# A change to a kernel

A Trainium2 kernel in raw Bass. Each change is traced through the code before it is run; then its result is given, and at the end why.

## The inputs

From the reference program:

~~~python
kernel_name = 'mk_xattn_ffn_d2_seqx_r8_65f710'
~~~

The reference program's inputs, by name, type and shape:

~~~text
x: float32 [64, 128, 128]
ctx_1024: float32 [64, 77, 128]
L0_xattn_Wq: float32 [128, 128]
L0_xattn_bq: float32 [128]
L0_xattn_Wk: float32 [128, 128]
L0_xattn_bk: float32 [128]
L0_xattn_Wv: float32 [128, 128]
L0_xattn_bv: float32 [128]
L0_xattn_Wo: float32 [128, 128]
L0_xattn_bo: float32 [128]
L0_ffn_norm1_w: float32 [128]
L0_ffn_norm2_w: float32 [128]
L0_ffn_Wq: float32 [128, 128]
L0_ffn_Wdkv: float32 [64, 128]
L0_ffn_Wuk: float32 [128, 64]
L0_ffn_Wuv: float32 [128, 64]
L0_ffn_Wo: float32 [128, 128]
L0_ffn_ln_g: float32 [64]
L0_ffn_ln_b: float32 [64]
L0_ffn_gate_w: float32 [4, 128]
L0_ffn_gate_b: float32 [4]
L0_ffn_W1: float32 [4, 512, 128]
L0_ffn_b1: float32 [4, 512]
L0_ffn_W2: float32 [4, 128, 512]
L0_ffn_b2: float32 [4, 128]
L1_xattn_Wq: float32 [128, 512]
L1_xattn_Wk: float32 [128, 512]
L1_xattn_Wv: float32 [128, 512]
L1_xattn_Wo: float32 [512, 128]
L1_xattn_bo: float32 [128]
L1_ffn_router_w: float32 [8, 128]
L1_ffn_expert_w1: float32 [8, 512, 128]
L1_ffn_expert_w2: float32 [8, 128, 512]
~~~

## The kernel

This version passes the check below. Parts that the changes do not touch are left out, as marked.

~~~python
import numpy as np
from contextlib import ExitStack
import concourse.bass as bass
from concourse import mybir
F32 = mybir.dt.float32
F16 = mybir.dt.float16
BF16 = mybir.dt.bfloat16
U16 = mybir.dt.uint16
I32 = mybir.dt.int32
ALU = mybir.AluOpType
ACT = mybir.ActivationFunctionType
AX = mybir.AxisListType
P = 128
D = 128
NB = 64
KC = 77
GB = 4
NG = NB // GB
# ... lines 19 to 25 left out
LAT = 64
# ... lines 27 to 31 left out
SPLIT_COLS = [
    ("ctx", NB * KC),
    ("a_q", D), ("a_k", D), ("a_v", D), ("a_o", D), ("a_bo", D),
    ("m_q", D), ("m_qs", D), ("m_kv", LAT), ("m_k", D), ("m_ks", D), ("m_v", D), ("m_o", D),
# ... lines 36 to 51 left out
def lin(g, mult, add=0):
    i, c = g
    return mult * c + add if i is None else i * (2 * mult) + (mult * c + add)
def shift(g, by):
    return g[0], g[1] + by
def is_first(g):
    return g[0] is None and g[1] == 0
# ... lines 59 to 66 left out
def lin2(h, mult, add=0):
    i, k = h
    return mult * k + add if i is None else i * mult + (mult * k + add)
def groups(engine, body, width=2):
    for c in range(4):
        body((None, c), c % 2, True, True)
    with engine.Fori(2, (NG - width) // 2, width // 2) as i:
        for c in range(width):
            body((i, c), c % 2, True, True)
    for c in range(NG - width, NG):
        body((None, c), c % 2, c + 1 < NG, c + 2 < NG)
# ... lines 78 to 83 left out
def product(pe, out, left, right, first=True, last=True, check=True):
# ... lines 85 to 89 left out
def load_and_split(nc, c, src, pairs):
    n, STAGES = NSPLIT // CH, 4
    hi, lo = c["parts"].hi, c["parts"].lo
    with ExitStack() as ctx:
# ... lines 94 to 112 left out
        def _(dve):
            dve.memset(c["Ks"][:].bitcast(F32), 0.0).then_inc(zeroed, 1)
            dve.memset(c["ng"][:].bitcast(F32), 0.0).then_inc(zeroed, 1)
            for k in range(n):
                dve.wait_ge(hi_done, k + 1)
                dve.tensor_tensor(lo[:, k * CH:(k + 1) * CH], stage[:, k % STAGES, :], hi[:, k * CH:(k + 1) * CH],
                                  ALU.subtract).then_inc(lo_done, 1)
# ... lines 120 to 124 left out
def narrow_attention(nc, c, X, Y, latent):
    W, SM = c["parts"], c["small"]
    NK = P if latent else KC
    tag = "m" if latent else "a"
    USES = 8 if latent else 4
    SENT = 3 * HQ + 3
    with ExitStack() as ctx:
# ... lines 132 to 151 left out
        if latent:
# ... lines 153 to 155 left out
            lstats, laggr = sb("lstats", [P, GB, 6], F32), sb("laggr", [P, GB, 2], F32)
            lvar, lrstd = sb("lvar", [P, GB], F32), sb("lrstd", [P, GB], F32)
            latn = xn[:, :, 0:LAT]
            lt = xn[0:LAT, :, :].rearrange("p b d -> p (b d)")
            lh, ll = sb("lh", [LAT, TG], F16), sb("ll", [LAT, TG], F16)
# ... lines 161 to 164 left out
        pP = pb("pP", [P, 512])
# ... lines 166 to 170 left out
        used, hi_made, evac = sem("used"), sem("hi_made"), sem("evac")
        rope_sum, rope_lo = sem("rope_sum"), sem("rope_lo")
        lat_st, lat_agg, lat_rstd, lat_lo = sem("lat_st"), sem("lat_agg"), sem("lat_rstd"), sem("lat_lo")
        sent = sem("sent")
        m_ready, m_max, neg, mt_ready, mt_kept = (sem("m_ready"), sem("m_max"), sem("neg"), sem("mt_ready"),
                                                  sem("mt_kept"))
        s_ready, exp_done, pv_ready, os_kept = sem("s_ready"), sem("exp_done"), sem("pv_ready"), sem("os_kept")
        t1_ready, rec_done, on_done, t2_ready = sem("t1_ready"), sem("rec_done"), sem("on_done"), sem("t2_ready")
        oh_done, ol_done, wo_ready, res_done = sem("oh_done"), sem("ol_done"), sem("wo_ready"), sem("res_done")
# ... lines 180 to 206 stand in the diff
            return None if is_first(g) else (shift(g, -1), b - by + GB)
        def walk(engine, begin, step, finish):
            begin()
            groups(engine, lambda g, p, nxt, nxt2: [step(g, p, b, nxt, nxt2) for b in range(GB)])
# ... lines 211 to 218 stand in the diff
        def stack(engine, g, p, what):
            if what == "q":
                engine.wait_ge(rope_lo, lin(g, 2, 1)) if latent else engine.wait_ge(evac, use(g, "q") + 1)
            else:
                engine.wait_ge(rope_lo, lin(g, 2, 2)) if latent else engine.wait_ge(evac, use(g, "k") + 1)
            settle(engine, c)
            wait(engine, s_ready, lin(g, 2 * GB, -2 * GB))
# ... lines 226 to 233 left out
        def _(pe):
            pe.wait_ge(zeroed, 3)
            def project(what, g, p):
                u = use(g, what)
                wait(pe, evac, u)
                if what == "x":
                    pe.wait_ge(rms_r if latent else x_norm, lin(g, GB, GB))
                    for b in range(GB):
                        mm = pe.transpose(pP[:, b * P:(b + 1) * P], xn[:, b, :], c["ident"][:])
                elif what in ("q", "qs"):
                    wait(pe, evac, use(g, "x") + 1)
                    mm = product(pe, pP[:, :TG], W.of(f"{tag}_{what}", 0, D), (xh[:], xl[:]))
                elif what in ("k", "ks") and not latent:
                    mm = product(pe, pP[:, :GB * KC], W.of("a_k", 0, D), W.of("ctx", lin(g, GB * KC), GB * KC))
                elif what in ("k", "ks"):
                    pe.wait_ge(lat_lo, lin(g, 1, 1))
                    mm = product(pe, pP[:, :TG], W.of(f"m_{what}", 0, D, LAT), (lh[:], ll[:]))
                elif what == "v":
                    for b in range(GB):
                        if latent:
                            s = slice(b * P, (b + 1) * P)
                            mm = product(pe, pP[:, s], (lh[:, s], ll[:, s]), W.of("m_v", 0, D, LAT))
                        else:
                            mm = product(pe, pP[:KC, b * P:(b + 1) * P], W.of("ctx", lin(g, GB * KC, b * KC), KC),
                                         W.of("a_v", 0, D))
                elif what == "lat":
                    wait(pe, evac, use(g, "x") + 1)
                    for b in range(GB):
                        s = slice(b * P, (b + 1) * P)
                        mm = product(pe, pP[:, b * LAT:(b + 1) * LAT], (xh[:, s], xl[:, s]), W.of("m_kv", 0, LAT))
                elif what == "latT":
                    settle(pe, c)
                    for b in range(GB):
                        mm = pe.transpose(pP[:LAT, b * P:(b + 1) * P], latn[:, b, :], c["ident"][:])
                mm.then_inc(used, 1)
            def maxima(p, b, half, g):
# ... lines 270 to 272 left out
                if latent:
# ... lines 274 to 278 left out
                for n in range(HQ):
                    for o in range(2):
                        s, hg = slice(64 * o, 64 * o + 64), 2 * half + n // 2
                        mm = pe.matmul(pM[:, 4 * o + n, :NK], Qs[s, p, hg, n % 2, b * P:(b + 1) * P],
                                       Ks[s, p, hg, b * NK:(b + 1) * NK], start=not latent, stop=True,
# ... lines 284 to 288 left out
            def scores(g, p, b, half):
                wait(pe, exp_done, lin(g, 2 * GB, 2 * b + half))
                if latent:
# ... lines 292 to 296 left out
                for gg in range(2):
                    for o in range(2):
                        s, hg = slice(64 * o, 64 * o + 64), 2 * half + gg
                        pe.matmul(pS[:NK, 4 * o + 2 * gg:4 * o + 2 * gg + 2, :], Ks[s, p, hg, b * NK:(b + 1) * NK],
                                  Qs[s, p, hg, :, b * P:(b + 1) * P], start=not latent and gg == 0, stop=False,
# ... lines 302 to 310 left out
            def values(g, p, b):
                wait(pe, exp_done, lin(g, 2 * GB, 2 * b + 2))
                wait(pe, os_kept, lin(g, GB, b))
                if b == 0:
                    pe.wait_ge(evac, use(g, "v") + 1)
# ... lines 316 to 330 left out
            def project_output(g, b):
                pe.wait_ge(oh_done, lin(g, GB, b + 1))
                pe.wait_ge(ol_done, lin(g, GB, b + 1))
                if latent:
# ... lines 335 to 341 left out
            def begin():
                for what, k in start:
                    project(what, (None, k), k)
                maxima(0, 0, 0, (None, 0))
                maxima(0, 0, 1, (None, 0))
            def step(g, p, b, nxt, nxt2):
# ... lines 348 to 350 left out
                before = b > 0 or not is_first(g)
                two = earlier(g, b, 2)
                max_transpose(g, p, b)
                what, gw, far = slot(b, 0, g, nxt, nxt2)
                if what:
                    project(what, gw, None)
                if more:
                    maxima(pn, bn, 0, gn)
                if two:
                    turn_output(*two)
                scores(g, p, b, 0)
                if two:
                    project_output(*two)
                if before:
                    values(gp, pp, bp)
# ... lines 366 to 376 stand in the diff
                project_output(g, GB - 2)
                values(g, 1, GB - 1)
                turn_heads(g, GB - 1)
                turn_output(g, GB - 1)
                project_output(g, GB - 1)
            walk(pe, begin, step, finish)
        @block.scalar
        def _(act):
            def part(what, g, p):
                u = use(g, what)
                if what == "x":
                    act.wait_ge(used, u + 1)
                    if latent:
                        act.activation(xh[:], pP[:, :TG], ACT.Copy, scale=SM("n1")).then_inc(hi_made, 1)
                    else:
                        act.activation(xh[:], pP[:, :TG], ACT.Copy).then_inc(hi_made, 1)
                elif what in ("q", "k") and not latent:
                    dst, n = (qh, TG) if what == "q" else (kh, GB * KC)
                    act.wait_ge(used, u + 1)
                    stacked(act, g)
                    act.activation(dst[:, :n], pP[:, :n], ACT.Identity, bias=SM("b" + what)).then_inc(hi_made, 1)
                elif what in ("qs", "ks"):
                    dst = qh if what == "qs" else kh
                    stacked(act, g)
                    act.wait_ge(rope_sum, lin(g, 2, 1 if what == "qs" else 2))
                    act.activation(dst[:], t1[:, int(what == "ks"), :], ACT.Copy).then_inc(hi_made, 1)
                elif what == "v" and latent:
                    act.wait_ge(used, u + 1)
                    wait(act, pv_ready, lin(g, GB, -GB))
                    settle(act, c)
                    for b in range(GB):
                        cp = act.activation(V[:NK, p, b, :, 0:HD],
                                            pP[:NK, b * P:(b + 1) * P].rearrange("k (h d) -> k h d", h=H), ACT.Copy)
                    cp.then_inc(evac, 1)
                elif what == "latT":
                    act.wait_ge(used, u + 1)
                    wait(act, lat_lo, lin(g, 1, 0))
                    settle(act, c)
                    act.activation(lh[:], pP[:LAT, :TG], ACT.Identity, scale=SM("lg", LAT),
                                   bias=SM("lb", LAT)).then_inc(hi_made, 1)
                    act.activation(lt, pP[:LAT, :TG], ACT.Identity, scale=SM("lg", LAT),
                                   bias=SM("lb", LAT)).then_inc(evac, 1)
# ... lines 419 to 425 left out
            def rms_rows(g):
                act.wait_ge(ms_done, lin(g, 1, 1))
                if not is_first(g):
# ... lines 429 to 447 left out
            def output_hi(g, b):
                act.wait_ge(t2_ready, lin(g, GB, b + 1))
                wait(act, wo_ready, lin(g, GB, b))
                if latent:
# ... lines 452 to 454 left out
            def begin():
                act.wait_ge(zeroed, 3)
                if latent:
                    squares((None, 0))
                for what, k in start:
                    if latent and what == "x":
                        if k == 1:
                            squares((None, 1))
                        rms_rows((None, k))
# ... lines 464 to 490 stand in the diff
                keep_heads(g, GB - 1)
                output_hi(g, GB - 1)
            walk(act, begin, step, finish)
        @block.vector
        def _(dve):
            def norm_stats(g):
                for b in range(GB):
# ... lines 498 to 505 left out
            def norm_rows(g):
                dve.wait_ge(ln_rstd, lin(g, 1, 1))
                if not latent:
                    wait(dve, used, use(g, "x") - USES + 1)
                for b in range(GB):
                    n = bass.ds(lin(g, GB, b), 1)
                    dst = Y[:, n, :] if latent else xn[:, b:b + 1, :]
                    dve.tensor_scalar(dst, X[:, n, :], aggr[:, b, 0:1], rstd[:, b:b + 1], ALU.subtract,
                                      ALU.mult).then_inc(x_norm, 1)
            def part(what, g, p):
                u = use(g, what)
                if what == "x":
                    dve.wait_ge(hi_made, hi_count(g, what))
                    if latent:
                        dve.scalar_tensor_tensor(xl[:], pP[:, :TG], SM("n1"), xh[:], ALU.mult,
                                                 ALU.subtract).then_inc(evac, 1)
                    else:
                        dve.tensor_tensor(xl[:], pP[:, :TG], xh[:], ALU.subtract).then_inc(evac, 1)
                elif what in ("q", "k") and not latent:
                    hi, lo, n = (qh, ql, TG) if what == "q" else (kh, kl, GB * KC)
                    dve.wait_ge(hi_made, hi_count(g, what))
                    dve.scalar_tensor_tensor(lo[:, :n], pP[:, :n], SM("b" + what), hi[:, :n], ALU.add,
                                             ALU.subtract).then_inc(evac, 1)
                elif what in ("q", "qs", "k", "ks"):
                    dve.wait_ge(used, u + 1)
                    if what in ("q", "k"):
                        wait(dve, rope_lo, lin(g, 2, -1 if what == "q" else 0))
                    dst, table = (t1, "cos") if what in ("q", "k") else (t2, "sin")
                    dve.tensor_tensor(dst[:, int(what in ("k", "ks")), :].rearrange("p (b t) -> p b t", b=GB),
                                      pP[:, :TG].rearrange("p (b t) -> p b t", b=GB),
                                      c[table][:].rearrange("p (o t) -> p o t", o=1).to_broadcast([P, GB, P]),
                                      ALU.mult).then_inc(evac, 1)
                elif what == "v" and not latent:
                    dve.wait_ge(used, u + 1)
                    wait(dve, pv_ready, lin(g, GB, -GB))
                    for b in range(GB):
                        cp = dve.tensor_copy(V[:NK, p, b, :, 0:HD],
                                             pP[:NK, b * P:(b + 1) * P].rearrange("k (h d) -> k h d", h=H))
                    cp.then_inc(evac, 1)
                elif what == "lat":
                    dve.wait_ge(used, u + 1)
                    for b in range(GB):
                        dve.bn_stats(lstats[:, b, :], pP[:, b * LAT:(b + 1) * LAT]).then_inc(lat_st, 1)
                    for b in range(GB):
# ... lines 550 to 560 stand in the diff
                    wait(dve, neg, lin(g, GB, b))
                dve.tensor_reduce(out=mx[:, 8 * half:8 * half + 8], in_=pM[:, :, :NK], op=ALU.max,
                                  axis=AX.X).then_inc(m_max, 1)
            def negate(g, b):
                dve.wait_ge(m_max, lin(g, 2 * GB, 2 * b + 2))
                wait(dve, mt_ready, lin(g, GB, b))
                dve.tensor_scalar(ng[:, :, 0:2, 0:HQ], mx[:].rearrange("q (h o n) -> q o h n", h=2, o=2), -1.0 / SHIFT, None,
                                  ALU.mult).then_inc(neg, 1)
# ... lines 569 to 583 left out
            def output_lo(g, b):
                dve.wait_ge(oh_done, lin(g, GB, b + 1))
                if latent:
                    dve.tensor_tensor(ol[:], pO[:, :P], oh[:], ALU.subtract).then_inc(ol_done, 1)
                else:
                    dve.scalar_tensor_tensor(ol[:], pO[:, :P], SM("bv"), oh[:], ALU.add,
                                             ALU.subtract).then_inc(ol_done, 1)
            def residual(g, b):
                n = bass.ds(lin(g, GB, b), 1)
                dve.wait_ge(wo_ready, lin(g, GB, b + 1))
                R = Y if latent else X
                dve.tensor_tensor(R[:, n, :], pO[:, :D].rearrange("p (o d) -> p o d", o=1), R[:, n, :],
                                  ALU.add).then_inc(res_done, 1)
            def begin():
                dve.memset(pV[:], 0.0).then_inc(zeroed, 1)
                dve.memset(mx[:], 0.0).then_inc(zeroed, 1)
                dve.memset(var[:], 0.0).then_inc(zeroed, 1)
                dve.wait_ge(zeroed, 3)
                for what, k in start:
                    if what == "x":
# ... lines 604 to 609 stand in the diff
            def step(g, p, b, nxt, nxt2):
                gn, pn, bn = (g, p, b + 1) if b < GB - 1 else (shift(g, 1), 1 - p, 0)
                gp, pp, bp = (g, p, b - 1) if b else (shift(g, -1), 1 - p, GB - 1)
                more = nxt or b < GB - 1
                before = b > 0 or not is_first(g)
                two = earlier(g, b, 2)
                if not latent:
                    keep_max(g, b)
                what, gw, far = slot(b, 0, g, nxt, nxt2)
                if what:
                    part(what, gw, (p + far) % 2)
# ... lines 621 to 623 left out
                    take_max(gn, bn, 0)
                if two:
                    residual(*two)
                if b == 0 and nxt2:
                    norm_stats(shift(g, 2))
                if b == 1 and nxt2:
                    norm_rows(shift(g, 2))
# ... lines 631 to 641 stand in the diff
                residual(g, GB - 2)
                divide(g, GB - 1)
                output_lo(g, GB - 1)
                residual(g, GB - 1)
            walk(dve, begin, step, finish)
        @block.gpsimd
        def _(pool):
# ... lines 649 to 654 left out
            per = 3 if latent else 1
# ... lines 656 to 659 left out
            def row_root(g):
                return lin(g, per, 1) if not latent else own_count(g, "rows")
            def own_count(g, what):
                return lin(g, 3, {"rows": 1, "squares": 2, "lat": 3}[what])
# ... lines 664 to 666 left out
            def latents(g):
                root(g, lambda: pool.wait_ge(lat_agg, lin(g, GB, GB)), own_count(g, "lat"), laggr[:, :, 1], lrstd[:],
                     1.0, LN_EPS, lvar[:], lat_rstd)
            def rope(what, g):
                if what in ("qs", "ks"):
                    k = 0 if what == "qs" else 1
                    hi, lo = (qh, ql) if what == "qs" else (kh, kl)
                    pool.wait_ge(evac, use(g, what) + 1)
# ... lines 675 to 678 left out
                    pool.tensor_tensor(lo[:], t1[:, k, :], hi[:], ALU.subtract).then_inc(rope_lo, 1)
                elif what == "latT":
                    pool.wait_ge(evac, use(g, what) + 1)
                    pool.wait_ge(hi_made, hi_count(g, what))
                    pool.tensor_tensor(ll[:], lt, lh[:], ALU.subtract).then_inc(lat_lo, 1)
                elif what == "lat":
                    latents(g)
# ... lines 686 to 691 left out
            def step(g, p, b, nxt, nxt2):
                if b == 0 and nxt2:
                    rows(shift(g, 2))
                for half_ in (0, 1):
                    what, gw, far = slot(b, half_, g, nxt, nxt2)
                    if what:
                        rope(what, gw)
# ... lines 699 to 701 left out
            if latent:
# ... lines 703 to 725 left out
BS = 8
KEEP = 3
# ... lines 728 to 731 left out
class Routing:
    def __init__(self, nc, c, ctx, second, X, S):
        self.c, self.second, self.X, self.S = c, second, X, S
# ... lines 735 to 737 left out
        E, NR = self.E, self.NR
# ... lines 739 to 755 left out
        self.slots, self.index = sb("slots", [P, 2 * GB, NR], F32), sb("index", [P, 2, 2 * GB, NR], I32)
# ... lines 757 to 766 left out
    def free_rows(self, engine, g):
        i, r = g
        before = 16 * GB * self.NR
        wait(engine, self.sent[r % 4], before * (r // 4) if i is None else i * (before // 2) + before * (r // 4))
# ... lines 771 to 776 left out
    def turn(self, pe, g, bank, part):
        n = GB // self.parts
        pe.wait_ge(self.rows, lin(g, GB, n * (part + 1)))
        for b in range(n):
            mm = pe.transpose(bank[:, b * P:(b + 1) * P], self.R[:, g[1] % 4, n * part + b, 0, 0:D],
# ... lines 782 to 825 left out
    def hi(self, act, g, bank, part):
        n = TG // self.parts
        act.wait_ge(self.turned, lin(g, self.parts, part + 1))
        wait(act, self.scored, lin(g, 1, 0))
        scale = {} if self.second else {"scale": self.c["small"]("n2")}
        act.activation(self.XH[:, n * part:n * part + n], bank[:, 0:n], ACT.Copy, **scale).then_inc(self.hi_made, 1)
# ... lines 832 to 838 left out
    def norm(self, dve, g):
        dve.wait_ge(self.rstd_done, lin(g, 1, 1))
        self.free_rows(dve, g)
        for b in range(GB):
            dve.tensor_scalar(self.R[:, g[1] % 4, b:b + 1, 0, 0:D], self.S[:, bass.ds(lin(g, GB, b), 1), :],
                              self.aggr[:, b, 0:1], self.rstd[:, b:b + 1], ALU.subtract,
                              ALU.mult).then_inc(self.rows, 1)
    def lo(self, dve, g, bank, part):
        n = TG // self.parts
        s = slice(n * part, n * part + n)
        dve.wait_ge(self.hi_made, lin(g, self.parts, part + 1))
        if self.second:
            dve.tensor_tensor(self.XL[:, s], bank[:, 0:n], self.XH[:, s], ALU.subtract).then_inc(self.lo_made, 1)
        else:
            dve.scalar_tensor_tensor(self.XL[:, s], bank[:, 0:n], self.c["small"]("n2"), self.XH[:, s], ALU.mult,
                                     ALU.subtract).then_inc(self.lo_made, 1)
# ... lines 855 to 861 left out
        self.after(dve, h, n, dve.tensor_reduce(out=value[:], in_=logits[:], op=ALU.max, axis=AX.X))
# ... lines 863 to 868 left out
        E, first = self.E, (g[1] % 2) * GB
# ... lines 870 to 872 left out
    def pick(self, dve, h, part):
        logits, chosen = self.logits, self.chosen
        if part == 0:
            dve.wait_ge(self.kept, lin2(h, 2, 2))
            self.first_max(dve, h, 1, self.v1, chosen[:, :, 0, :])
        elif self.second:
# ... lines 879 to 881 left out
            dve.tensor_tensor(self.d1[:], self.v2[:], self.v1[:], ALU.subtract).then_inc(self.differed, 1)
# ... lines 883 to 885 left out
    def weigh(self, dve, h):
        slot = self.pair_rows(h)
        first = lambda r: slot[:, :, r, D + 1:D + 2].rearrange("p b o -> p (b o)")
# ... lines 889 to 892 left out
    def stand(self, dve, h, bank):
# ... lines 894 to 904 left out
        self.after(dve, h, n + 2, dve.tensor_reduce(out=self.slots[:], in_=self.spot[:], op=ALU.add, axis=AX.X))
# ... lines 906 to 908 left out
        dve.tensor_copy(self.index[:, h[1] % 2], self.slots[:]).then_inc(self.indexed, 1)
# ... lines 910 to 924 left out
    def send(self, pool, h, first, count):
# ... lines 926 to 931 left out
        for n in range(first, first + count):
            b, r = n // self.NR, n % self.NR
            slot = 2 * q + b // GB
            pool.indirect_dma_start(
                out=self.rows_dram, out_offset=bass.IndirectOffsetOnAxis(ap=self.index[:, q, b, r:r + 1], axis=0),
                in_=self.R[:, slot, b % GB, r, :], in_offset=None).then_inc(self.sent[slot], 16)
    def all_sent(self, engine):
        for k in range(4):
            engine.wait_ge(self.sent[k], 16 * GB * self.NR * (NG // 4))
class Tables:
# ... lines 942 to 971 left out
    def count(self, dve):
# ... lines 973 to 984 left out
        then(dve.tensor_tensor(counts[:], running[:, 0, :E], self.base8[:, 0, :E], ALU.subtract))
# ... lines 986 to 1014 left out
def wide_attention(nc, c, X, late, late_hi, late_lo):
    CL = NLATE // NG
    W = c["parts"]
    HB = WH_ // 2
    with ExitStack() as ctx:
# ... lines 1020 to 1042 left out
        pO, pP, pY, pR = pb("pO", [P, HB, P]), pb("pP", [P, 512]), pb("pY", [P, 512]), pb("pR", [P, 512])
# ... lines 1044 to 1046 left out
        own, used, hi_made, evac = sem("own"), sem("used"), sem("hi_made"), sem("evac")
# ... lines 1048 to 1054 left out
        def use(g, what, b=0):
            return lin(g, 2 * GB, 2 * b + int(what == "k"))
        def earlier(g, b, by):
            if b >= by:
                return g, b - by
            return None if is_first(g) else (shift(g, -1), b - by + GB)
        def routed(g):
            made, scored, before = [None if g[0] is None and g[1] < by else shift(g, -by) for by in (1, 2, 3)]
            odd = g[1] % 2
            return made, scored, pair(scored) if scored and odd else None, pair(before) if before and not odd else None
        def leaving(g, b):
            far, first, count = (4, 4 + 3 * b, 3) if g[1] % 2 else (3, 2 * b - 4, 2 if b > 1 else 0)
            return (None, 0, 0) if g[0] is None and g[1] < far else (pair(shift(g, -far)), first, count)
# ... lines 1068 to 1071 left out
        LAST, BEFORE = (None, NG - 1), (None, NG - 2)
        ENDING, END = pair((None, NG - 3)), pair(LAST)
        @block.tensor
        def _(pe):
            def project(what, g, b):
                wait(pe, evac, use(g, what, b))
                if what == "q":
                    pe.wait_ge(x_lo, lin(g, 1, 1))
                    mm = product(pe, pP[:, :TG], W.of("w_q", b * P, P), (xh[:, g[1] % 2, :], xl[:, g[1] % 2, :]))
                else:
                    mm = product(pe, pP[:, :GB * KC], W.of("w_k", b * P, P), W.of("ctx", lin(g, GB * KC), GB * KC))
                mm.then_inc(used, 1)
# ... lines 1084 to 1088 left out
            def project_values(g, b, nxt2):
                wait(pe, v_kept, lin(g, GB, b))
                scored = routed(g)[1]
                if b == 0 and is_first(g):
                    pe.wait_ge(x_lo, 2)
                elif b == 1 and scored:
                    pe.wait_ge(route.lo_made, lin(scored, 1, 1))
                elif b == GB - 1 and nxt2:
# ... lines 1097 to 1099 left out
            def scores(g, p, b):
                wait(pe, exp_done, lin(g, GB, b))
                if b == 0:
                    pe.wait_ge(evac, use(g, "k", HB - 1) + 1)
# ... lines 1104 to 1138 left out
            def begin():
                turn_rows((None, 0))
                for b in range(HB):
                    project("q", (None, 0), b)
                    project("k", (None, 0), b)
                pe.wait_ge(x_lo, 1)
                turn_rows((None, 1))
            def routing(g, b):
# ... lines 1147 to 1149 left out
                elif b == 2 and scored:
# ... lines 1151 to 1154 left out
                elif b == 3 and scored:
                    pe.wait_ge(route.kept, lin(scored, 1, 1))
                    settle(pe, c)
            def step(g, p, b, nxt, nxt2):
# ... lines 1159 to 1169 left out
                if nxt:
                    project("q", shift(g, 1), b)
# ... lines 1172 to 1177 left out
                if nxt:
                    project("k", shift(g, 1), b)
# ... lines 1180 to 1203 left out
        def _(act):
            def part(what, g, p, b):
                act.wait_ge(used, use(g, what, b) + 1)
                if what == "q":
                    act.activation(Qh[:, p, b, :], pP[:, :TG], ACT.Copy).then_inc(hi_made, 1)
                else:
                    act.activation(Kh[:, p, b, :], pP[:, :GB * KC], ACT.Copy).then_inc(hi_made, 1)
# ... lines 1211 to 1234 left out
            def begin():
                rows_hi((None, 0))
                for b in range(HB):
                    part("q", (None, 0), 0, b)
                    part("k", (None, 0), 0, b)
                rows_hi((None, 1))
            def step(g, p, b, nxt, nxt2):
# ... lines 1242 to 1247 left out
                if nxt:
                    part("q", shift(g, 1), 1 - p, b)
                exps(g, b)
                if nxt:
                    part("k", shift(g, 1), 1 - p, b)
# ... lines 1253 to 1270 left out
        def _(dve):
# ... lines 1272 to 1278 left out
            def norm_rows(g, start=0, count=GB):
                dve.wait_ge(ln_rstd, lin(g, 1, 1))
                if not is_first(g):
                    dve.wait_ge(x_turned, lin(g, 1, 0))
                for b in range(start, start + count):
                    dve.tensor_scalar(xn[:, b:b + 1, :], X[:, bass.ds(lin(g, GB, b), 1), :], aggr[:, b, 0:1],
                                      rstd[:, b:b + 1], ALU.subtract, ALU.mult).then_inc(x_norm, 1)
            def part(what, g, p, b):
                dve.wait_ge(hi_made, use(g, what, b) + 1)
                if what == "q":
                    dve.tensor_tensor(Ql[:, p, b, :], pP[:, :TG], Qh[:, p, b, :], ALU.subtract).then_inc(evac, 1)
                else:
                    dve.tensor_tensor(Kl[:, p, b, :], pP[:, :GB * KC], Kh[:, p, b, :], ALU.subtract).then_inc(evac, 1)
            def rows_lo(g):
                dve.wait_ge(x_hi, lin(g, 1, 1))
                dve.tensor_tensor(xl[:, g[1] % 2, :], pR[:, :TG], xh[:, g[1] % 2, :], ALU.subtract).then_inc(x_lo, 1)
# ... lines 1295 to 1303 left out
            def output_lo(g, b):
                dve.wait_ge(oh_done, lin(g, GB, b + 1))
                dve.tensor_tensor(ol[:, b % 2], pO[:], oh[:, b % 2], ALU.subtract).then_inc(ol_done, 1)
# ... lines 1307 to 1311 left out
            def begin():
# ... lines 1313 to 1317 left out
                for b in range(HB):
                    part("q", (None, 0), 0, b)
                    part("k", (None, 0), 0, b)
                rows_lo((None, 1))
                dve.wait_ge(route.brought, 16 * len(route.tables))
            def step(g, p, b, nxt, nxt2):
# ... lines 1324 to 1330 left out
                if nxt:
                    part("q", shift(g, 1), 1 - p, b)
# ... lines 1333 to 1336 left out
                elif b < GB - 1 and nxt2:
# ... lines 1338 to 1353 left out
                if nxt:
                    part("k", shift(g, 1), 1 - p, b)
# ... lines 1356 to 1383 left out
        def _(pool):
# ... lines 1385 to 1391 left out
            def split_late(g):
# ... lines 1393 to 1397 left out
                pool.tensor_tensor(late_lo[:, cols], stage[:], late_hi[:, cols],
                                   ALU.subtract).then_inc(late_lo_done, 1)
# ... lines 1400 to 1425 left out
            def finish():
# ... lines 1427 to 1434 left out
                pool.wait_ge(late_lo_done, NG)
            walk(pool, begin, step, finish)
        @block.sync
        def _(sp):
            def load_late(g, p, nxt, nxt2):
                wait(sp, late_lo_done, lin(g, 1, 0))
                sp.dma_start(stage[:], late[:, bass.ds(lin(g, CL), CL)]).then_inc(late_loaded, 16)
# ... lines 1442 to 1444 left out
            sp.wait_ge(late_loaded, 16 * NG)
            tables.fill(sp, 0)
def mixture(nc, c, X, S, second, parts, out=None):
    W, SM = c["parts"], c["small"]
    E = E1 if second else E0
    NR = 2 if second else 1
# ... lines 1451 to 1455 left out
    rows_dram, back = c[f"{tag}_rows"], c[f"{tag}_back"]
    with ExitStack() as ctx:
# ... lines 1458 to 1478 left out
        slots = sb("slots", [P, BS, NR], F32)
        index = sb("index", [P, KEEP, BS, NR], I32)
# ... lines 1481 to 1509 left out
        def at(k, mult=1, add=0):
            i, r = k
            return mult * r + add if i is None else i * (RING * mult) + (mult * r + add)
        def later(k, by):
            return k[0], k[1] + by
        def turns(k, mult=1, add=0):
            i, r = k
            return mult * (r // RING) + add if i is None else i * mult + (mult * (r // RING) + add)
        def tiles(engine, body, bring=None):
            whole = K // RING
            def some(i, first, count):
                more = min(count + 1, K - first) if i is None else count + 1
                values = entries(engine, bring, (i, first), more) if bring is not None else None
                for n in range(count):
                    k = (i, first + n)
                    nxt, nxt2 = (True, True) if i is not None else (first + n + 1 < K, first + n + 2 < K)
# ... lines 1526 to 1531 left out
        def entries(engine, tensor, k, count):
            src = tensor[0:1, k[1]:k[1] + count] if k[0] is None else tensor[0:1, bass.ds(at(k), count)]
            _, values = nc.values_load_multi_w_load_instructions(
                src, engines=[engine.engine], min_val=0, max_val=(E - 1 if tensor is which_i else E * CAP),
                skip_runtime_bounds_check_because="the tables are held to this range where they are made")
            return values
        def slot(g):
            return (g // GS) % KEEP, slice((g % GS) * GB, (g % GS + 1) * GB)
# ... lines 1540 to 1542 left out
        token_major = back.rearrange("(n p r) d -> p n r d", p=P, r=NR)
        @block.tensor
        def _(pe):
            def turn(g):
                pe.wait_ge(rows, GB * (g + 1))
                wait(pe, lo_made, g - 1)
                s, at_ = slot(g)
# ... lines 1550 to 1594 left out
            def lower(k, half, e):
# ... lines 1596 to 1600 left out
                for f in range(2):
                    for s in range(SUB):
                        ts, final = slice(s * P, (s + 1) * P), half == 1 and f == 1
                        y = pL[:, k[1] % 2, s * D:(s + 1) * D]
                        mm = product(pe, y, (gh[:, u, f, ts], gl[:, u, f, ts]), parts(1, e * FF + (2 * half + f) * D, D),
# ... lines 1606 to 1612 left out
            for g in range(NG):
                if g + 1 < NG:
# ... lines 1615 to 1639 left out
        def _(act):
# ... lines 1641 to 1646 left out
            def split(g):
                s, at_ = slot(g)
# ... lines 1649 to 1658 left out
            for g in range(NG):
                split(g)
                if not second and g + 2 < NG:
# ... lines 1662 to 1705 left out
            if second:
                for g in range(NG):
                    act.wait_ge(summed, 2 * (g + 1))
                    act.dma_start(by_group(out.rearrange("n t d -> t n d"), g), by_group(X, g)).then_inc(stored, 16)
                act.wait_ge(stored, 16 * NG)
        @block.gpsimd
        def _(pool):
# ... lines 1713 to 1724 left out
            def send(s, part):
                if part == 0:
# ... lines 1727 to 1730 left out
                for b in range(part * GB, (part + 1) * GB):
                    for r in range(NR):
                        pool.indirect_dma_start(
                            out=rows_dram, out_offset=bass.IndirectOffsetOnAxis(ap=index[:, s % KEEP, b, r:r + 1], axis=0),
# ... lines 1735 to 1741 left out
            for g in range(NG):
                if g + 2 < NG:
# ... lines 1744 to 1748 left out
            for part in range(GS):
                send(NSUP - 1, part)
            def give_back(k, e, en, nxt, nxt2):
# ... lines 1752 to 1754 left out
                for s in range(SUB):
                    pool.indirect_dma_start(
                        out=back, out_offset=bass.IndirectOffsetOnAxis(ap=G[:, r, s, D:D + 1].bitcast(I32), axis=0),
# ... lines 1758 to 1761 left out
        def _(dve):
# ... lines 1763 to 1769 left out
            def norm(g):
                dve.wait_ge(rstd_done, g + 1)
                s, at_ = slot(g)
                if g % GS == 0:
                    wait(dve, sent[s], sends * (g // GS // KEEP))
                for b in range(GB):
                    src, dst = S[:, g * GB + b, :], R[:, s, at_.start + b, 0, 0:D]
                    if second:
                        dve.tensor_scalar(dst, src, aggr[:, g % 2, b, 0:1], rstd[:, g % 2, b:b + 1], ALU.subtract,
# ... lines 1779 to 1783 left out
            def split(g):
                dve.wait_ge(hi_made, g + 1)
                if second:
                    dve.tensor_tensor(XL[:, g % 2, :], pX[:, g % 2, :], XH[:, g % 2, :], ALU.subtract).then_inc(lo_made, 1)
                else:
                    dve.scalar_tensor_tensor(XL[:, g % 2, :], pX[:, g % 2, :], SM("n2"), XH[:, g % 2, :], ALU.mult,
                                             ALU.subtract).then_inc(lo_made, 1)
# ... lines 1791 to 1800 left out
                then(dve.tensor_tensor(marked[:], marked[:], c["first"][:, :, :E].to_broadcast([P, BS, E]), ALU.mult))
                then(dve.tensor_reduce(out=d2[:], in_=marked[:], op=ALU.max, axis=AX.X))
                then(dve.tensor_tensor(onehot, marked[:], over(d2), ALU.is_equal))
            def pick(s):
# ... lines 1805 to 1811 left out
                if second:
                    then(dve.scalar_tensor_tensor(logits[:], chosen[:, :, 0, :], -3.0e38, logits[:], ALU.mult, ALU.add))
                    first_max(v2, chosen[:, :, 1, :])
                    dve.tensor_tensor(d1[:], v2[:], v1[:], ALU.subtract).then_inc(differed, 1)
# ... lines 1816 to 1828 left out
            def stand(s):
# ... lines 1830 to 1834 left out
                for r in range(NR):
                    then(dve.tensor_tensor(spot[:], place[:], chosen[:, :, r, :], ALU.mult))
                    then(dve.tensor_reduce(out=slots[:, :, r], in_=spot[:], op=ALU.add, axis=AX.X))
                dve.tensor_copy(index[:, s % KEEP], slots[:]).then_inc(indexed, 1)
# ... lines 1839 to 1864 left out
            def split_tile(k):
                dve.wait_ge(t_hi, at(k, 1, 1))
                if second:
                    dve.tensor_tensor(TL[:, k[1] % 2, :], pX[:, k[1] % 2, 0:TS], TH[:, k[1] % 2, :],
                                      ALU.subtract).then_inc(t_lo, 1)
                else:
                    dve.scalar_tensor_tensor(TL[:, k[1] % 2, :], pX[:, k[1] % 2, 0:TS], SM("n2"), TH[:, k[1] % 2, :],
                                             ALU.mult, ALU.subtract).then_inc(t_lo, 1)
            def rest(k, half):
# ... lines 1874 to 1877 left out
                dve.tensor_tensor(gl[:, u], g32[:, half], gh[:, u], ALU.subtract).then_inc(lo, 1)
# ... lines 1879 to 1889 left out
            def before_(k):
                if k[0] is None and k[1] == 0:
# ... lines 1892 to 1905 left out
            for g in range(NG):
                if second and g + 2 < NG:
                    statistics(g + 2)
                if g + 1 < NG:
# ... lines 1910 to 1915 left out
                elif g:
# ... lines 1917 to 1923 left out
            for g in range(NG):
# ... lines 1925 to 1930 left out
        def _(sp):
# ... lines 1932 to 1953 left out
            for g in range(NG):
# ... lines 1955 to 1957 left out
def experts(nc, c, X, second, parts, out=None):
    W, SM = c["parts"], c["small"]
    E = E1 if second else E0
    NR = 2 if second else 1
# ... lines 1962 to 1964 left out
    rows_dram, back = c[f"{tag}_rows"], c[f"{tag}_back"]
    with ExitStack() as ctx:
# ... lines 1967 to 1984 left out
        def at(k, mult=1, add=0):
            i, r = k
            return mult * r + add if i is None else i * (RING * mult) + (mult * r + add)
        def later(k, by):
            return k[0], k[1] + by
        def turns(k, mult=1, add=0):
            i, r = k
            return mult * (r // RING) + add if i is None else i * mult + (mult * (r // RING) + add)
        def tiles(engine, body, bring=None):
            whole = K // RING
            def some(i, first, count):
                more = min(count + 1, K - first) if i is None else count + 1
# ... lines 1997 to 2016 left out
        def _(pe):
# ... lines 2018 to 2033 left out
            def lower(k, half, e):
# ... lines 2035 to 2039 left out
                for f in range(2):
                    for s in range(SUB):
                        ts, final = slice(s * P, (s + 1) * P), half == 1 and f == 1
# ... lines 2043 to 2066 left out
        def _(act):
# ... lines 2068 to 2104 left out
            if second:
# ... lines 2106 to 2108 left out
                act.wait_ge(stored, 16 * NG)
# ... lines 2110 to 2122 left out
        def _(dve):
            def split_tile(k):
                dve.wait_ge(t_hi, at(k, 1, 1))
                if second:
                    dve.tensor_tensor(TL[:, k[1] % 2, :], pX[:, k[1] % 2, 0:TS], TH[:, k[1] % 2, :],
                                      ALU.subtract).then_inc(t_lo, 1)
                else:
                    dve.scalar_tensor_tensor(TL[:, k[1] % 2, :], pX[:, k[1] % 2, 0:TS], SM("n2"), TH[:, k[1] % 2, :],
                                             ALU.mult, ALU.subtract).then_inc(t_lo, 1)
            def rest(k, half):
# ... lines 2133 to 2136 left out
                dve.tensor_tensor(gl[:, u], g32[:, half], gh[:, u], ALU.subtract).then_inc(lo, 1)
# ... lines 2138 to 2184 left out
def build(nc, ins, out):
    ctx = ExitStack()
    with ctx:
# ... lines 2188 to 2206 left out
        for tag, count, choices in (("e0", E0, 1), ("e1", E1, 2)):
            c[f"{tag}_rows"] = nc.dram_tensor(f"{tag}_rows", (count * CAP + TS, ROW), F32, kind="Internal").ap()
            c[f"{tag}_back"] = nc.dram_tensor(f"{tag}_back", (NB * P * choices, D), F32, kind="Internal").ap()
# ... lines 2210 to 2273 left out
def lay_out(a):
# ... lines 2275 to 2298 left out
    late = np.concatenate([up(a["L1_ffn_expert_w1"]), down(a["L1_ffn_expert_w2"])], axis=1)
# ... lines 2300 to 2317 left out
~~~

## The check

Each version is built for the chip and then run in the instruction-level simulator with its race detector on. The run must end, and the outputs must be finite and agree with the reference within bounds. A version can fail by a data race, a semaphore race, a deadlock, NaN or inf, wrong values, a read of memory that it has not written, or a refusal by the build. The simulator fills memory that was never written with NaN and refuses most reads of bytes that still belong to an earlier tile. The race detector takes semaphore waits and drains, with what follows from them, as order. Queue order serves between TensorE's matmuls and transposes, except in the row-tile case below; on another engine it does not order a compute instruction's write after an earlier compute instruction's read, whatever the distance. It also counts as data races, when nothing orders them, two engines on one PSUM bank and 32-partition quadrant, reads included; two matmuls from different row tiles of one tiling mode into one bank and quadrant; and two Pool instructions in which different Q7 cores both read or both write the same 16 partitions, the cores being counted from each operand's start partition. A wait on an engine's compute instruction covers its earlier compute instructions. Most reads of SBUF or PSUM bytes last written under another tensor's name are refused, padding included.

## Change 1, to the kernel above

~~~diff
--- before.py
+++ after.py
@@ -180,27 +180,28 @@
         own = sem("own")
         block = ctx.enter_context(nc.Block())
         if latent:
-            order = ["q", "qs", "k", "ks", "v", "x", "lat", "latT"]
-            first_use = 3
+            order = ["latT", "q", "qs", "k", "ks", "x", "lat", "v"]
+            first_use = 2
         else:
             order = ["q", "k", "v", "x"]
             first_use = 1
         def use(g, what):
-            back = 1 if what in ("x", "lat", "latT") else 0
-            return lin(g, USES, first_use + order.index(what) - back * USES)
+            back, skipped = int(what in ("x", "lat")), int(latent and is_first(g) and what in ("x", "lat"))
+            return lin(g, USES, first_use + order.index(what) - back * USES + skipped)
         if latent:
-            slots = {(0, 0): "q", (0, 1): "qs", (1, 0): "k", (1, 1): "ks", (2, 0): "v", (2, 1): "x",
-                     (3, 0): "lat", (3, 1): "latT"}
+            slots = {(0, 0): "latT", (0, 1): "q", (1, 0): "qs", (1, 1): "k", (2, 0): "ks", (2, 1): "x",
+                     (3, 0): "lat", (3, 1): "v"}
         else:
             slots = {(0, 0): "q", (0, 1): "k", (1, 0): "v", (2, 0): "x"}
         def slot(b, half, g, nxt, nxt2):
             what = slots.get((b, half))
-            if what in ("x", "lat", "latT"):
+            if what in ("x", "lat"):
                 return (what, shift(g, 2), 2) if nxt2 else (None, None, 0)
             return (what, shift(g, 1), 1) if what and nxt else (None, None, 0)
-        start_x = ["x", "lat", "latT"] if latent else ["x"]
-        start = ([(w, 0) for w in start_x] + [(w, 0) for w in order if w not in start_x]
-                 + [(w, 1) for w in start_x])
+        if latent:
+            start = [(w, 0) for w in ("x", "lat", "latT", "q", "qs", "k", "ks")] + [("x", 1), ("lat", 1), ("v", 0)]
+        else:
+            start = [("x", 0), ("q", 0), ("k", 0), ("v", 0), ("x", 1)]
         def earlier(g, b, by):
             if b >= by:
                 return g, b - by
@@ -211,8 +212,8 @@
             finish()
         def hi_count(g, what):
             per = [w for w in order if w in (("x", "qs", "ks", "latT") if latent else ("x", "q", "k"))]
-            lead = 2 if latent else 1
-            back = 1 if what in ("x", "latT") else 0
+            lead = 1
+            back = 1 if what == "x" else 0
             return lin(g, len(per), lead + per.index(what) + 1 - back * len(per))
         def stacked(engine, g):
             wait(engine, sent, lin(g, 16 * SENT, 0))
@@ -366,11 +367,13 @@
                 if more:
                     maxima(pn, bn, 1, gn)
                 what, gw, far = slot(b, 1, g, nxt, nxt2)
-                if what:
+                if what and not latent:
                     project(what, gw, None)
                 scores(g, p, b, 1)
                 if before:
                     turn_heads(gp, bp)
+                if what and latent:
+                    project(what, gw, None)
             def finish():
                 g = (None, NG - 1)
                 turn_output(g, GB - 2)
@@ -464,27 +467,28 @@
                     part(what, (None, k), k)
             def step(g, p, b, nxt, nxt2):
                 one, two = earlier(g, b, 1), earlier(g, b, 2)
+                first, ga, far_a = slot(b, 0, g, nxt, nxt2)
+                second, gb, far_b = slot(b, 1, g, nxt, nxt2)
                 if latent:
                     keep_max(g, b)
-                what, gw, far = slot(b, 0, g, nxt, nxt2)
-                if what:
-                    part(what, gw, (p + far) % 2)
+                elif first:
+                    part(first, ga, (p + far_a) % 2)
                 if two:
                     output_hi(*two)
                 exps(g, p, b, 0)
+                if latent and first:
+                    part(first, ga, (p + far_a) % 2)
                 if one:
                     keep_heads(*one)
                 if latent and b == 1 and nxt2:
                     squares(shift(g, 2))
                 if latent and b == 2 and nxt2:
                     rms_rows(shift(g, 2))
-                what, gw, far = slot(b, 1, g, nxt, nxt2)
-                late = what in ("qs", "ks")
-                if what and not late:
-                    part(what, gw, (p + far) % 2)
+                if second and not latent:
+                    part(second, gb, (p + far_b) % 2)
                 exps(g, p, b, 1)
-                if late:
-                    part(what, gw, (p + far) % 2)
+                if second and latent:
+                    part(second, gb, (p + far_b) % 2)
             def finish():
                 g = (None, NG - 1)
                 output_hi(g, GB - 2)
@@ -550,11 +554,12 @@
                         dve.wait_ge(lat_st, lin(g, GB, b + 1))
                         settle(dve, c)
                         dve.bn_aggr(laggr[:, b, :], lstats[:, b, :]).then_inc(lat_agg, 1)
-                    dve.wait_ge(lat_rstd, lin(g, 1, 1))
-                    for b in range(GB):
-                        ts = dve.tensor_scalar(latn[:, b, :], pP[:, b * LAT:(b + 1) * LAT], laggr[:, b, 0:1],
-                                               lrstd[:, b:b + 1], ALU.subtract, ALU.mult)
-                    ts.then_inc(evac, 1)
+            def latents(g):
+                dve.wait_ge(lat_rstd, lin(g, 1, 1))
+                for b in range(GB):
+                    ts = dve.tensor_scalar(latn[:, b, :], pP[:, b * LAT:(b + 1) * LAT], laggr[:, b, 0:1],
+                                           lrstd[:, b:b + 1], ALU.subtract, ALU.mult)
+                ts.then_inc(evac, 1)
             def take_max(g, b, half):
                 dve.wait_ge(m_ready, lin(g, 2 * GB, 2 * b + half + 1))
                 if half == 0:
@@ -604,6 +609,8 @@
                         norm_stats((None, k))
                         norm_rows((None, k))
                     part(what, (None, k), k)
+                    if what == "lat":
+                        latents((None, k))
                 take_max((None, 0), 0, 0)
                 take_max((None, 0), 0, 1)
                 negate((None, 0), 0)
@@ -631,11 +638,15 @@
                 if more:
                     take_max(gn, bn, 1)
                     negate(gn, bn)
+                if what == "lat":
+                    latents(gw)
                 what, gw, far = slot(b, 1, g, nxt, nxt2)
-                if what:
+                if what and not latent:
                     part(what, gw, (p + far) % 2)
                 if before:
                     divide(gp, bp)
+                if what and latent:
+                    part(what, gw, (p + far) % 2)
             def finish():
                 g = (None, NG - 1)
                 output_lo(g, GB - 2)
~~~

### Trace

1. The hunks in order.
 - Hunk 1: `order`, `first_use`, `use`, `slots`, `slot` and `start`. These number the turns of PSUM tensor `pP` and drive every wait on `used` and `evac`. Latent `order` now ends with x, lat, v.
 - Hunk 2: `hi_count`, the values awaited on `hi_made`.
 - Hunk 3: the latent second-half `project` on TensorE moves behind `scores(.,1)` and `turn_heads`.
 - Hunk 4: the latent parts on ScalarE move behind the `exps`.
 - Hunk 5: the normalisation of `lat` leaves `part` and becomes `latents`. It touches `latn`, `pP`, `lat_rstd` and `evac`.
 - Hunk 6: `begin` on VectorE calls `latents` right after `lat`.
 - Hunk 7: `step` on VectorE calls `latents(gw)` behind the maxima, and the second latent part goes behind `divide`.

2. Does the new numbering match issue order at the start? With USES 8 and `first_use` 2:
 - Group 0 has latT 2, q 3, qs 4, k 5, ks 6. For x, 2+5-8+1 = 0; for lat, 2+6-8+1 = 1; for v, 2+7 = 9.
 - Group 1 has x 8+7-8 = 7 and lat 8.
 - `start` issues x0, lat0, latT0, q0, qs0, k0, ks0, x1, lat1, v0, which is 0 through 9 without a gap.
 
 The `skipped` term accounts for v having no turn before group 0. The opening agrees.

3. A middle trip, step of group 0. The slots give latT(1), q(1), qs(1), k(1), ks(1), x(2), lat(2), v(1). Their uses are 10, 11, 12, 13, 14, then 16+7-8 = 15, 16, and 8+9 = 17. Step 1 starts with latT(2) = 18. In the `Fori`, i runs 2 to 6 with c 0 and 1, which is groups 4 to 13; `lin` yields 8*(2i+c) plus the same offsets. Each of these steps has `nxt` and `nxt2` true, so eight turns are made and eight numbers used. The steady state is consistent.

4. `hi_count` for latent: `per` is latT, qs, ks, x and `lead` is 1. Group 0 gives x 1+3+1-4 = 1, latT 2, qs 3, ks 4. Group 1 gives x 4+5-4 = 5 and latT 6. Production is x0, latT0, qs0, ks0, x1, latT1, so the values match. At the tail ks(15) is 60+4 = 64, and no later `hi_made` producer in that phase needs a number past the missing x(16). For non-latent, `order`, `first_use`, `lead` and the x `back` are as before; this closes.

5. Does one use give exactly one `evac`? The printed increments of the latent pass are:
 - x on VectorE, `xl` with `.then_inc(evac, 1)`.
 - q, qs, k, ks on VectorE, one each.
 - Latent v on ScalarE, `cp.then_inc(evac, 1)` on the last copy.
 - lat on VectorE, `ts.then_inc(evac, 1)`, now in `latents`.
 - latT on ScalarE, with the write of `lt`.
 
 So `evac` equals the number of turns actually made.

6. The tail is where turns are omitted. `groups` ends with `body((None, c), c % 2, c + 1 < NG, c + 2 < NG)` for c = 14 and 15, NG being 64/4 = 16. For c = 14, `nxt` is 15 < 16, true, and `nxt2` is 16 < 16, false. `slot` returns nothing for x and lat when `nxt2` is false, yet returns `("v", (None, 15), 1)` because `nxt` is true. Is v(15) then numbered for the turns really made?
 - Step 13 belongs to the loop and has `nxt2` true. It ends with x(15) = 120+7-8 = 119, lat(15) = 120, v(14) = 112+9 = 121.
 - Step 14 makes latT(15) = 122, q 123, qs 124, k 125, ks 126. x(16) and lat(16), which would be 127 and 128, are not made.
 - `use((None, 15), "v")` = 8*15 + 2 + 7 = 129. `skipped` is zero because `is_first` holds only for group 0.

7. Following that number on TensorE: `project("v", (None, 15), None)` begins with `u = use(g, what)` and `wait(pe, evac, u)`, so it waits for `evac` to reach 129. Turns 0 to 126 have been made, hence `evac` can reach 127 at most. The remaining producer is the evacuation of v(15) itself, which ScalarE performs after `act.wait_ge(used, u + 1)`, that is 130, while `used` also stands at 127. TensorE waits on ScalarE and ScalarE on TensorE. The body of `wait` is left out; that it waits for the given value is what its uses show, and ScalarE's wait is a plain `wait_ge` in any case.

8. Could anything supply the missing two counts? The old order put x, lat and latT last, so its omitted numbers lay past every awaited one. Moving v behind x and lat removes that. No printed line increments `evac` or `used` outside the turns, and `finish` adds none. Even were TensorE let through, `values` for group 15 waits `evac` at `use(g, "v") + 1` = 130, beyond the 128 that all turns together would give.

9. Remaining places. Does the moved `latents` on VectorE depend on something behind it? It waits `lat_rstd`, which Pool derives from `lat_agg`, posted by the `lat` part earlier in the same step. The maxima between them need TensorE's `maxima`, which TensorE issues after `project("lat")` without waiting on that evacuation, as far as printed. No cycle appears there.

10. Could buffer `xn` race first? `latn` and `lt` share it. TensorE's latT turn waits `evac` up to lat's evacuation before reading `latn`, and ScalarE writes `lt` only after `used` counts that transpose. The guard of `rms_rows` against Pool's read of `lt` sits in left-out lines 429 to 447, so it is not judged. `lh` and `ll` are read by v(g) before latT(g+1) takes its turn, and ScalarE's wait on `used` for latT covers that earlier read. Writes of `xh` for x(g+2) follow q and qs of g+1 through `used` likewise.

11. Weighing: the opening and the loop are consistent, and no printed line shows an earlier race. In the second-to-last group, v(15) awaits 129 on a semaphore that stops at 127, on every schedule, since the two turns numbered before it do not exist. The forecast is that the latent pass stops there with TensorE, ScalarE and those depending on them waiting for ever.

Verdict before the run: it deadlocks (chance of passing: 3 in 100).

### Result

The version deadlocked.

~~~text
DeadlockException: Deadlock detected!
simulate(): machine quiescent with 41 timeline(s) still parked — deadlock:
  core 0 I-10772: parked on SemWait { wait: SyncWait { sync_type: semaphore, id: 140, ant_name: Some("m_oh_done"), wait_mode: sem_ge_imm, wait_value: Some(59), wait_reg: None }, receive_overhead_ns: 7 }
  core 0 I-11380: parked on SemWait { wait: SyncWait { sync_type: semaphore, id: 97, ant_name: Some("barrier_Pool_Activation_PE_DVE_SP_release"), wait_mode: sem_ge_imm, wait_value: Some(1), wait_reg: None }, receive_overhead_ns: 0 }
  core 0 I-11382: parked on SemWait { wait: SyncWait { sync_type: semaphore, id: 96, ant_name: Some("barrier_Pool_Activation_PE_DVE_SP_gather"), wait_mode: sem_ge_imm, wait_value: Some(4), wait_reg: None }, receive_overhead_ns: 8 }
  core 0 I-8258: parked on SemWait { wait: SyncWait { sync_type: semaphore, id: 119, ant_name: Some("m_evac"), wait_mode: sem_ge_imm, wait_value: Some(129), wait_reg: None }, receive_overhead_ns: 29 }
[cut]
~~~

## Trying a fix

Steps 6 and 7 found this fault: in the printed part, I-8258 waits for `m_evac` 129, v(15)'s number, while only 127 turns precede it. The message is cut before any `used` wait. `use` must drop two for this v alone, keeping the new order.

~~~diff
--- before.py
+++ after.py
@@ -188,5 +188,6 @@
         def use(g, what):
             back, skipped = int(what in ("x", "lat")), int(latent and is_first(g) and what in ("x", "lat"))
-            return lin(g, USES, first_use + order.index(what) - back * USES + skipped)
+            unmade = 2 * int(latent and what == "v" and g[0] is None and g[1] == NG - 1)
+            return lin(g, USES, first_use + order.index(what) - back * USES + skipped - unmade)
         if latent:
             slots = {(0, 0): "latT", (0, 1): "q", (1, 0): "qs", (1, 1): "k", (2, 0): "ks", (2, 1): "x",
~~~

v(15) becomes turn 127: TensorE waits for 127, supplied by ks(15), ScalarE waits for `used` 128, and `values` waits for `evac` 128, the final total. Every other number stays, and `g[0] is None` keeps loop groups out. No later turn follows v(15), so nothing else shifts. The risk is a race hidden by the deadlock, chiefly in left-out guards such as lines 429 to 447; the printed orders look sound. Chance of passing: 86 in 100.

The patched version passed the check.

The run confirms that the new numbers let the latent pass end and that no race or wrong value shows behind the deadlock in the simulator; the patched version was not run on a chip. The patch cures the fault: it corrects one turn's number, adds no wait and gives up no part of the change. The printed lines show no other place to mend.

## Why change 1 failed

The deciding rule comes from the code: a wait can end only if the increments really made reach its value, and a turn that `slot` does not issue makes none.

The kernel before the change put v ahead of x, lat and latT, so v of group 15 was 120 + 3 + 4 = 127 and the omitted numbers began at 128. A chip would hang as well (not run); the Trainium skill's "Debugging Trainium Hangs" page names unsatisfiable semaphore waits as a cause.

The trace in hindsight. The forecast was right, by the true cause, and steps 6 and 7 decided it. Recounted, these hold: the opening numbers 0 to 9 in step 2, `hi_count` ending at 64 in step 4, and in step 6 x and lat of group 15 at 119 and 120, v of group 14 at 121, latT to ks of group 15 at 122 to 126. Step 7 took the left-out body of `wait` from its uses; the parked wait confirms the awaited value. Step 10 left the guard between `rms_rows` and Pool's read of `lt` unjudged, since its lines are left out. The patched version passes the check with those lines untouched, which settles that doubt for the simulator only.

To carry over. When turns on a shared buffer are reordered and numbered by a formula, recount the last groups, where some turns are skipped: a turn placed behind a skipped one awaits a count that is never made, unless the formula leaves the skipped turns out.
